# A change to a kernel

A Trainium2 kernel in raw Bass. Each change is traced through the code before it is run; then its result is given, and at the end why.

## The inputs

From the reference program:

~~~python
kernel_name = 'mk_decoder_preln_d4_seqx_r4_38baa7'
~~~

The reference program's inputs, by name, type and shape:

~~~text
x: float32 [16, 128, 256]
ctx_768: float32 [16, 128, 192]
L0_attn_Wq: float32 [256, 256]
L0_attn_bq: float32 [256]
L0_attn_Wk: float32 [256, 256]
L0_attn_bk: float32 [256]
L0_attn_Wv: float32 [256, 256]
L0_attn_bv: float32 [256]
L0_attn_Wo: float32 [256, 256]
L0_attn_bo: float32 [256]
L0_xattn_Wq: float32 [256, 256]
L0_xattn_bq: float32 [256]
L0_xattn_Wk: float32 [192, 256]
L0_xattn_bk: float32 [256]
L0_xattn_Wv: float32 [192, 256]
L0_xattn_bv: float32 [256]
L0_xattn_Wo: float32 [256, 256]
L0_xattn_bo: float32 [256]
L0_xattn_ln_gamma: float32 [256]
L0_xattn_ln_beta: float32 [256]
L0_ffn_Wr: float32 [256, 32]
L0_ffn_br: float32 [32]
L0_ffn_Wg_s: float32 [256, 128]
L0_ffn_bg_s: float32 [128]
L0_ffn_Wu_s: float32 [256, 128]
L0_ffn_bu_s: float32 [128]
L0_ffn_Wd_s: float32 [128, 256]
L0_ffn_bd_s: float32 [256]
L0_ffn_Wg: float32 [32, 256, 128]
L0_ffn_bg: float32 [32, 128]
L0_ffn_Wu: float32 [32, 256, 128]
L0_ffn_bu: float32 [32, 128]
L0_ffn_Wd: float32 [32, 128, 256]
L0_ffn_bd: float32 [32, 256]
L1_attn_W_q: float32 [256, 256]
L1_attn_W_k: float32 [256, 256]
L1_attn_W_v: float32 [256, 256]
L1_attn_W_o: float32 [256, 256]
L1_attn_centers: float32 [16, 64, 16]
L1_attn_log_scales: float32 [16, 64]
L1_attn_amplitudes: float32 [16, 64]
L1_xattn_Wq: float32 [256, 1024]
L1_xattn_Wk: float32 [192, 1024]
L1_xattn_Wv: float32 [192, 1024]
L1_xattn_Wo: float32 [1024, 256]
L1_xattn_bo: float32 [256]
L1_ffn_w_gate: float32 [1024, 256]
L1_ffn_w_up: float32 [1024, 256]
L1_ffn_w_down: float32 [256, 1024]
L2_attn_norm_w: float32 [256]
L2_attn_out_w_blk: float32 [256, 512]
L2_attn_out_b_blk: float32 [256]
L2_attn_f_in_w: float32 [1288, 256]
L2_attn_f_conv_w: float32 [768, 4]
L2_attn_f_conv_b: float32 [768]
L2_attn_f_dt_bias: float32 [8]
L2_attn_f_A_log: float32 [8]
L2_attn_f_D: float32 [8]
L2_attn_f_gnorm_w: float32 [512]
L2_attn_f_out_w: float32 [256, 512]
L2_attn_b_in_w: float32 [1288, 256]
L2_attn_b_conv_w: float32 [768, 4]
L2_attn_b_conv_b: float32 [768]
L2_attn_b_dt_bias: float32 [8]
L2_attn_b_A_log: float32 [8]
L2_attn_b_D: float32 [8]
L2_attn_b_gnorm_w: float32 [512]
L2_attn_b_out_w: float32 [256, 512]
L2_xattn_Wq: float32 [256, 512]
L2_xattn_Wk: float32 [192, 512]
L2_xattn_Wv: float32 [192, 512]
L2_xattn_Wout: float32 [512, 256]
L2_xattn_bout: float32 [256]
L2_ffn_Wg: float32 [256, 8]
L2_ffn_W1: float32 [8, 256, 512]
L2_ffn_W2: float32 [8, 512, 256]
L3_attn_proj_w: float32 [256, 256]
L3_attn_proj_b: float32 [256]
L3_attn_wq: float32 [16, 16, 16]
L3_attn_wk: float32 [16, 16, 16]
L3_xattn_Wq: float32 [256, 512]
L3_xattn_Wk: float32 [192, 512]
L3_xattn_Wv: float32 [192, 512]
L3_xattn_Wo: float32 [512, 256]
L3_xattn_bo: float32 [256]
L3_ffn_W_fc: float32 [1024, 256]
L3_ffn_b_fc: float32 [1024]
L3_ffn_A_fc: float32 [16, 256]
L3_ffn_B_fc: float32 [1024, 16]
L3_ffn_W_proj: float32 [256, 1024]
L3_ffn_b_proj: float32 [256]
L3_ffn_A_proj: float32 [16, 1024]
L3_ffn_B_proj: float32 [256, 16]
~~~

## The kernel

This version passes the check below. Parts that the changes do not touch are left out, as marked.

~~~python
from contextlib import ExitStack, contextmanager
import itertools
from itertools import count
import numpy as np
import concourse.bass as bass
from concourse import mybir
F32 = mybir.dt.float32
BF16 = mybir.dt.bfloat16
I32 = mybir.dt.int32
ALU = mybir.AluOpType
ACT = mybir.ActivationFunctionType
AX = mybir.AxisListType
# ... lines 13 to 16 left out
GROUP = 4
GROUPS = BATCH // GROUP
GT = GROUP * SEQ
TOKENS = BATCH * SEQ
# ... lines 21 to 31 left out
        self.side, self.coming, self.issued, self.mine = "left", [], [0, 0], 1
@contextmanager
def phase(k, title, signals):
# ... lines 35 to 38 left out
    with ExitStack() as stack:
        sems = {}
        for number, name in zip(mine, signals.split()):
            sems[name] = stack.enter_context(nc.semaphore(f"{title}{k.count}_{name}", num=number))
# ... lines 43 to 92 left out
        self.engine, self.sem, self.count = engine, sem, 0
# ... lines 94 to 132 left out
    for _, _, _, engine, _ in jobs:
# ... lines 134 to 137 left out
        rows, columns = jobs[n][:2]
# ... lines 139 to 196 left out
def feature_jobs(dst, weights, source, rows, width, bias=None, n0=0):
# ... lines 198 to 203 left out
def token_pairs(k, source, rows, j, weights, columns, bias=None):
# ... lines 205 to 208 left out
def residual_jobs(k, g, source, tiles, weights, bias=None):
    jobs = []
    for j in range(GROUP):
        x = k.x[:, bass.ds(g * GROUP + j, 1), :]
# ... lines 213 to 218 left out
        last = nc.vector.bn_stats(k.stats[:, j, :], source(j))
    link(last)
    for j in range(GROUP):
        last = nc.vector.bn_aggr(k.moments[:, j, :], k.stats[:, j, :])
# ... lines 223 to 228 left out
def norm_part(k, g, dst, banks=(0, 1), all_tokens=None):
    nc = k.nc
    part = Part("norm", "step measured rooted normed turned")
    def source(j):
        return k.x[:, bass.ds(g * GROUP + j, 1), :].rearrange("p o d -> p (o d)")
    @part.vector
    def _(dve, s):
# ... lines 236 to 244 left out
        if all_tokens is not None:
            nc.vector.tensor_copy(all_tokens[:, 1, bass.ds(g * GT, GT)], k.ps[:, banks[1], :])
# ... lines 247 to 256 left out
    def _(act, s):
# ... lines 258 to 261 left out
        if all_tokens is not None:
            nc.scalar.activation(all_tokens[:, 0, bass.ds(g * GT, GT)], k.ps[:, banks[0], :], ACT.Copy)
# ... lines 264 to 271 left out
def sb(k, stack, name, shape, dtype=F32):
    k.names += 1
    return stack.enter_context(k.nc.sbuf_tensor(f"{name}_{k.names}", shape, dtype, side=k.side))
# ... lines 275 to 293 left out
def l0_attn(k):
# ... lines 295 to 297 left out
    with ExitStack() as stack:
# ... lines 299 to 305 left out
        side = sb(k, stack, "side", [P, 2])
# ... lines 307 to 358 left out
        with phase(k, "attention", names) as (block, s_):
# ... lines 360 to 524 left out
            def _(act):
# ... lines 526 to 539 left out
                def take_job(job):
# ... lines 541 to 546 left out
                    elif kind == "k":
# ... lines 548 to 558 left out
                for s in slots:
# ... lines 560 to 574 left out
                    elif step is not None and step >= 2:
# ... lines 576 to 594 left out
def cross_attention(k, layer, heads, wo_name, bo_name, kept=None):
# ... lines 596 to 601 left out
    with ExitStack() as stack:
# ... lines 603 to 655 left out
        with phase(k, "cross", names) as (block, s_):
# ... lines 657 to 668 left out
            def _(pe):
                done = {"double": 0, "project": 0, "xturn": 0}
                def double_took(job):
# ... lines 672 to 675 left out
                    elif half:
# ... lines 677 to 854 left out
            def _(act):
# ... lines 856 to 897 left out
                for s in slots:
# ... lines 899 to 914 left out
                    elif step in (2, 3):
# ... lines 916 to 937 left out
class Kept:
    JOBS = [(kind, g, i) for g in range(GROUPS) for kind in ("keys", "values") for i in range(2)]
    PIECES = 3 * len(JOBS)
    def __init__(self, k, stack, layer, ring):
# ... lines 942 to 945 left out
        self.made, self.took = (stack.enter_context(nc.semaphore(f"{layer}_{m}")) for m in ("made", "took"))
        self.stored = [stack.enter_context(nc.semaphore(f"{layer}_stored{r}")) for r in range(ring)]
# ... lines 948 to 994 left out
def l0_xattn(k):
# ... lines 996 to 998 left out
    LENGTHS, OUTER, INNER = slice(0, 2 * GROUP), slice(2 * GROUP, 3 * GROUP), slice(3 * GROUP, 4 * GROUP)
    with ExitStack() as stack:
# ... lines 1001 to 1006 left out
        side = sb(k, stack, "side", [P, 2])
# ... lines 1008 to 1037 left out
        def jobs_of(s):
            g, jj = group_of(s), step_of(s)
            first, second, late = (), (), []
            if in_group(g):
                if jj < 2:
                    first, second = ("qk", g, 2 * jj), ("qk", g, 2 * jj + 1)
                elif jj == 2:
# ... lines 1045 to 1072 left out
        with phase(k, "attention", names) as (block, s_):
# ... lines 1074 to 1082 left out
            def _(pe):
# ... lines 1084 to 1100 left out
                def make(job):
# ... lines 1102 to 1111 left out
                    elif kind == "qk":
# ... lines 1113 to 1119 left out
                    elif kind == "v":
# ... lines 1121 to 1295 left out
            def _(act):
# ... lines 1297 to 1310 left out
                def take_job(job):
# ... lines 1312 to 1317 left out
                    elif kind == "k":
# ... lines 1319 to 1383 left out
def l0_ffn(k):
    nc = k.nc
    E, TOP, INNER = 32, 8, 128
    COLS = 2 * KD * INNER + DIM
    n = "L0_ffn_"
    SIZES = (4, 8, 4)
    FIRST = (0, 4, 12)
    CHUNKS = ((0,), (1, 2), (3,))
    TILES = [t * TOP + E - 1 for t in SIZES]
    BEGIN = [sum(TILES[:g]) for g in range(3)]
# ... lines 1394 to 1399 left out
    with ExitStack() as stack:
# ... lines 1401 to 1404 left out
        before = sb(k, stack, "before", [P, P])
# ... lines 1406 to 1413 left out
        rows = sb(k, stack, "rows", [P, BATCH, DIM])
# ... lines 1415 to 1420 left out
        top, total = sb(k, stack, "top", [P, 8, TOP]), sb(k, stack, "total", [P, 8])
        which, which_now = sb(k, stack, "which", [P, 8, TOP], mybir.dt.uint32), sb(k, stack, "which_now", [P, 8 * TOP])
        mine, slots = sb(k, stack, "mine", [P, E * 8]), sb(k, stack, "slots", [P, E * 8])
        is_it = sb(k, stack, "is_it", [P, GROUP * TOP, E])
        full, spare = sb(k, stack, "full", [P, E], I32), sb(k, stack, "spare", [P, E])
        ends, bases = sb(k, stack, "ends", [P, 3, E]), sb(k, stack, "bases", [P, 3, E])
        place = sb(k, stack, "place", [P, GROUP * TOP])
        index = sb(k, stack, "index", [P, FIRST[2], TOP], mybir.dt.uint32)
        share = sb(k, stack, "share", [P, FIRST[2], TOP])
        behind = sb(k, stack, "behind", [3 * E, max(TILES)])
        one_hot = sb(k, stack, "one_hot", [3 * E, ALL], BF16)
        owner = sb(k, stack, "owner", [1, ALL], I32)
        bias_parts = sb(k, stack, "bias_parts", [3 * E, DIM], BF16)
        tile_in = sb(k, stack, "tile_in", [P, 4, DIM])
        tileT = sb(k, stack, "tileT", [P, 2, DIM])
        gate, hidden, hiddenT = (sb(k, stack, m, [P, 2, INNER]) for m in ("gate", "hidden", "hiddenT"))
        tile_out = k.normed
        def index_of(tiles):
            if tiles.start >= FIRST[2]:
                return k.last_index[:, tiles.start - FIRST[2]:tiles.stop - FIRST[2], :]
            return index[:, tiles, :]
        def share_of(g):
            return k.last_share[:, :, :] if g == 2 else share[:, FIRST[g]:FIRST[g] + SIZES[g], :]
        def gate_bank(u):
            return k.ps[:, 2 + u % 2, 0:DIM]
        def hidden_bank(u):
            return k.ps[:, 4, sl(u % 2)]
        def out_bank(u):
            return k.ps[:, 5 + u % 2, 0:DIM]
        def turned_bank(m):
            return k.ps[:, m % 2, 0:DIM]
        JOBS = (("x", 0, 0), ("x", 0, 1), ("route", 0), ("rank", 0), ("shift", 0), ("own", 0), ("choose", 0),
                ("x", 1, 0), ("x", 1, 1), ("x", 2, 0), ("x", 2, 1), ("route", 1),
                ("rank", 1), ("shift", 1), ("own", 1), ("choose", 1), ("choose", 2), ("x", 3, 0), ("x", 3, 1), ("route", 2),
                ("rank", 2), ("shift", 2), ("own", 2), ("choose", 3))
        LATE = JOBS[-7:]
        LATE_AT = dict(zip(LATE, (1, 2, 4, 16, 24, 32, 38)))
        LATE_PIECES = (6, 8, 10, 12, 14, 18, 20, 22, 24, 28, 34)
        BANK = {"route": 7, "rank": 7, "shift": 0, "own": 0}
        LATE_BANK = 7
        TAKER = {"x": "act", "route": "act", "choose": "act", "rank": "dve", "shift": "dve", "own": "dve"}
        def bank_of(job):
            if job in LATE:
                return LATE_BANK
            if job[0] in BANK:
                return BANK[job[0]]
            return job[2] if job[0] == "x" else job[1] % 2
        def taken(job):
            return TAKER[job[0]], sum(TAKER[j[0]] == TAKER[job[0]] for j in JOBS[:JOBS.index(job) + 1])
        def job_before(job):
            same = [j for j in JOBS[:JOBS.index(job)] if bank_of(j) == bank_of(job)]
            return same[-1] if same else None
        def is_tile(u):
            return 0 <= u < ALL
        def group_of(m):
            return sum(m >= at for at in BEGIN) - 1
        def scatter_at(g, j):
            return (0, max(0, j - 6), BEGIN[1] + 2 + j)[g]
        def gather_at(g, j):
            return (BEGIN[1] + 36 + j, BEGIN[2] + 6 + j * 3 // 4)[g]
        COMBINED = {}
        for g in range(2):
            for t in range(FIRST[g], FIRST[g] + SIZES[g]):
                at = gather_at(g, TOP * (t - FIRST[g]) + TOP - 1) + 4
                if at + 2 < ALL:
                    for c in range(TOP):
                        COMBINED.setdefault(at + c // 3, []).append((t, c))
        LEFT = sorted(set(range(FIRST[2])) - {t for pieces in COMBINED.values() for t, _ in pieces})
        names = ("weighted split measured rooted normed step act_took dve_took made marked weighed padded indexed upped silued "
                 "multiplied hidden_turned hidden_copied downed out_taken tile_turned tile_copied combined read0 read1 read2 read3")
        with phase(k, "experts", names) as (block, s), ExitStack() as more:
            for r in range(4):
                s[f"wrote{r}"] = more.enter_context(nc.semaphore(f"experts_wrote{r}"))
            def job_taken(engine, job):
                by, at = taken(job)
                engine.wait_ge(s[f"{by}_took"], at)
            def job_made(engine, job):
                engine.wait_ge(s["made"], JOBS.index(job) + 1)
            @block.sync
            def _(sp):
                fetch_next(k, sp)
                sp.dma_start(experts[:, E, :], k.w[n + "experts"][:, E, :]).then_inc(s["weighted"], 16)
                for part in range(4):
                    at = slice(8 * part, 8 * part + 8)
                    sp.dma_start(experts[:, at, :], k.w[n + "experts"][:, at, :]).then_inc(s["weighted"], 16)
                for m in range(ALL + 7):
                    if m < ALL:
                        g = group_of(m)
                        if m == BEGIN[g]:
                            sp.wait_ge(k.scattered[g], 16 * TOP * SIZES[g])
                        if m >= 4:
                            sp.wait_ge(s["tile_turned"], m - 3)
                        sp.dma_start(tile_in[:, m % 4, :], rows_dram[g][sl(m - BEGIN[g]), :]).then_inc(s[f"read{m % 4}"], 16)
                    if m >= 7:
                        j = m - 7
                        g = group_of(j)
                        sp.wait_ge(s["out_taken"], j + 1)
                        sp.dma_start(back_dram[g][sl(j - BEGIN[g]), :], tile_out[:, j % 4, :]).then_inc(s[f"wrote{j % 4}"], 16)
                for r in range(4):
                    sp.wait_ge(s[f"wrote{r}"], 16 * len(range(r, ALL, 4)))
            @block.gpsimd
            def _(pool):
                pool.wait_ge(k.zeroed, 16 * len(rows_dram))
                for g in range(3):
                    for chunk in CHUNKS[g]:
# ... lines 1526 to 1533 stand in the diff
                    pool.wait_ge(k.scattered[g], 16 * TOP * SIZES[g])
                for g in range(2):
                    for r in range(4):
                        pool.wait_ge(s[f"wrote{r}"], 16 * len(range(r, BEGIN[g] + TILES[g], 4)))
                    for t in range(FIRST[g], FIRST[g] + SIZES[g]):
                        if t >= 2:
# ... lines 1540 to 1545 stand in the diff
            def _(pe):
                expert_of = {}
                def make(job):
                    kind, i = job[0], job[1]
                    bank = k.ps[:, bank_of(job), :]
                    if job_before(job):
                        job_taken(pe, job_before(job))
                    if kind == "x":
                        kt = job[2]
                        pe.wait_ge(s["normed"], GROUP * i + GROUP)
                        for j in range(GROUP):
                            last = nc.tensor.transpose(bank[:, sl(j)], rows[:, GROUP * i + j, sl(kt)], k.ident[:, :])
                    elif kind == "route":
                        if i == 0:
                            landed(k, pe)
                        for j in range(SIZES[i]):
                            chunk = CHUNKS[i][j // GROUP]
                            if j % GROUP == 0:
                                job_taken(pe, ("x", chunk, 1))
                            out = bank[:, sl(j, E)]
                            nc.tensor.matmul(out, k.ones[0:1, :], br[0:1, :], start=True, stop=False)
                            for kt in range(KD):
                                last = nc.tensor.matmul(out, xT[chunk][:, kt, sl(j % GROUP)], wr[:, kt, :], start=False, stop=kt == KD - 1)
                    elif kind == "rank":
                        width = E * SIZES[i]
                        pe.wait_ge(s["marked"], i + 1)
                        nc.tensor.matmul(bank[:, 0:width], before[:, :], mine[:, 0:width], start=True, stop=True)
                        last = nc.tensor.matmul(bank[:, 256:256 + width], k.ones[:, :], mine[:, 0:width], start=True, stop=True)
                    elif kind == "shift":
                        job_taken(pe, ("rank", i))
                        nc.tensor.transpose(bank[0:3 * E, 0:P], ends[:, :, :].rearrange("p a e -> p (a e)"), k.ident[:, :])
                        last = nc.tensor.transpose(bank[0:3 * E, P:2 * P], bases[:, :, :].rearrange("p a e -> p (a e)"), k.ident[:, :])
                    elif kind == "own":
                        last = nc.tensor.matmul(bank[0:1, 256:256 + TILES[i]], k.ones[0:E, 0:1], behind[0:E, 0:TILES[i]], start=True, stop=True)
                    else:
                        pe.wait_ge(s["weighed"], (0, 1, 1, 2)[i] + 1)
                        for j in range(GROUP):
                            last = nc.tensor.transpose(bank[0:E + 1, sl(j)], chosen[:, GROUP * (i == 2) + j, :], k.ident[:, :])
                    last.then_inc(s["made"], 1)
                def weight(u, at, width):
                    if not is_tile(u):
                        return experts[:, E, at:at + width]
                    return experts[:, bass.ds(expert_of[u], 1), at:at + width].rearrange("p o d -> p (o d)")
                def turn(m):
                    if m == 0:
                        for job in (("choose", 2), ("own", 1)):
                            job_taken(pe, job)
                    if m % BATCHED == 0:
                        count = min(BATCHED, ALL - m)
                        if m <= BEGIN[2] < m + count:
                            job_taken(pe, ("own", 2))
                        _, values = nc.values_load_multi_w_load_instructions(
                            owner[0:1, m:m + count], engines=[mybir.EngineType.PE], min_val=0, max_val=E - 1,
                            skip_runtime_bounds_check_because="the owners are clamped to the last expert")
                        expert_of.update({m + j: value for j, value in enumerate(values)})
                    pe.wait_ge(s[f"read{m % 4}"], 16 * (m // 4 + 1))
                    if m >= 2:
                        pe.wait_ge(s["tile_copied"], m - 1)
                    for kt in range(KD):
                        last = nc.tensor.transpose(turned_bank(m)[:, sl(kt)], tile_in[:, m % 4, sl(kt)], k.ident[:, :])
                    last.then_inc(s["tile_turned"], 1)
                def up(u):
                    if u >= 2:
                        pe.wait_ge(s["multiplied"], u - 1)
                    t = u - ALL
# ... lines 1611 to 1626 left out
                def down(u):
                    if u >= 2:
                        pe.wait_ge(s["out_taken"], u - 1)
# ... lines 1630 to 1649 left out
            def _(act):
# ... lines 1651 to 1654 left out
                def take_job(job):
# ... lines 1656 to 1660 left out
                    elif kind == "route":
                        if i >= 1:
                            act.wait_ge(s["weighed"], i)
                        out = affinity[:, 0:SIZES[i], :].rearrange("p t e -> p (t e)")
                        source, function = bank[:, 0:E * SIZES[i]], ACT.Sigmoid
# ... lines 1666 to 1695 left out
            def _(dve):
# ... lines 1697 to 1727 left out
                def mark(g):
                    T = SIZES[g]
# ... lines 1730 to 1742 left out
                    v.tensor_copy(which_now[:, 0:T * TOP], which[:, 0:T, :].rearrange("p t c -> p (t c)"))
# ... lines 1744 to 1747 left out
                    v.tensor_tensor(share_of(g), top[:, 0:T, :], total[:, 0:T].unsqueeze(2).broadcast_to([P, T, TOP]), ALU.mult)
# ... lines 1749 to 1752 left out
                def find(g, half):
                    now = which_now[:, sl(half, GROUP * TOP)].unsqueeze(2).broadcast_to([P, GROUP * TOP, E])
                    link(v.tensor_tensor(is_it[:, :, :], now, numbers[:, :].unsqueeze(1).broadcast_to([P, GROUP * TOP, E]), ALU.is_equal))
                def rank(g):
                    T = SIZES[g]
# ... lines 1758 to 1778 left out
                    for half, chunk in enumerate(CHUNKS[g]):
                        if half:
                            find(g, half)
                        mine_now = mine_slots.rearrange("p (e t) -> p t e", e=E)[:, sl(half, GROUP), :].unsqueeze(2).broadcast_to([P, GROUP, TOP, E])
# ... lines 1783 to 1788 left out
                def own(g):
# ... lines 1790 to 1793 left out
                    v.scalar_tensor_tensor(one_hot[:, BEGIN[g]:BEGIN[g] + count], tile_number[:, 0:count], bank[0:3 * E, P:P + 1],
# ... lines 1795 to 1797 left out
                    v.tensor_scalar(owner[0:1, BEGIN[g]:BEGIN[g] + count], bank[0:1, 256:256 + count], float(E - 1), None, ALU.min).then_inc(s["dve_took"], 1)
                def take(u):
                    dve.wait_ge(s["downed"], u + 1)
                    if is_tile(u):
                        if u >= 4:
                            dve.wait_ge(s[f"wrote{u % 4}"], 16 * (u // 4))
                        v.tensor_copy(tile_out[:, u % 4, :], out_bank(u)).then_inc(s["out_taken"], 1)
                    else:
                        t = u - ALL
                        v.tensor_tensor(k.x[:, t, :], out_bank(u), k.x[:, t, :], ALU.add).then_inc(s["out_taken"], 1)
# ... lines 1808 to 1817 left out
                def combine(t, c):
                    if c == 0:
                        dve.wait_ge(k.gathered[t % 2], 16 * TOP * (t // 2 + 1))
                    last = v.scalar_tensor_tensor(k.x[:, t, :], rows[:, TOP * (t % 2) + c, :], share[:, t, c:c + 1], k.x[:, t, :], ALU.mult, ALU.add)
                    if c == TOP - 1:
# ... lines 1823 to 1848 left out
                for t in LEFT:
                    for c in range(TOP):
                        combine(t, c)
def l2_ffn(k):
    nc = k.nc
    n = "L2_ffn_"
    E, INNER, TOP = 8, 512, TOKENS // 8
    M = INNER // P
    COLS = KD * INNER + M * DIM
    TILES = BATCH + E - 1
# ... lines 1859 to 1862 left out
    with ExitStack() as stack:
# ... lines 1864 to 1866 left out
        same, earlier, before, inner, order = (sb(k, stack, m, [P, P]) for m in ("same", "earlier", "before", "inner", "order"))
# ... lines 1868 to 1872 left out
        rows = sb(k, stack, "rows", [P, BATCH, DIM])
# ... lines 1874 to 1922 left out
        with phase(k, "route", names) as (block, s), ExitStack() as more:
            for m in names2.split():
                s[m] = more.enter_context(nc.semaphore(f"experts_{m}"))
            @block.sync
            def _(sp):
# ... lines 1928 to 1930 left out
                for i in range(TILES + 4):
                    if i < TILES:
                        if i == 0:
                            sp.wait_ge(k.scattered[3], 16 * BATCH)
# ... lines 1935 to 1943 left out
            def _(pool):
                pool.wait_ge(s["normed"], BATCH)
                pool.wait_ge(s["indexed"], 1)
                for t in range(BATCH):
                    nc.gpsimd.indirect_dma_start(rows_dram[:, :], bass.IndirectOffsetOnAxis(index[:, t:t + 1], 0), rows[:, t, :], None).then_inc(k.scattered[3], 16)
                pool.wait_ge(k.scattered[3], 16 * BATCH)
            @block.tensor
            def _(pe):
# ... lines 1952 to 2003 left out
                def weight(i, at, width):
                    return experts[:, bass.ds(expert_of[i], 1), at:at + width].rearrange("p o d -> p (o d)")
# ... lines 2006 to 2061 left out
            def _(dve):
# ... lines 2063 to 2075 left out
                link(v.memset(counts[:, :], float(TOP)))
# ... lines 2077 to 2086 left out
                for i in range(STEPS):
# ... lines 2088 to 2092 left out
                    link(v.scalar_tensor_tensor(passed[:, :], count_bank, float(TOP), candidate[:, :].bitcast(F32), ALU.is_ge, ALU.mult))
# ... lines 2094 to 2098 left out
                link(v.tensor_scalar(need[:, :], above_bank, -1.0, float(TOP), ALU.mult, ALU.add))
# ... lines 2100 to 2152 left out
def l3_ffn(k):
    nc = k.nc
    INNER, RANK = 1024, 16
# ... lines 2156 to 2353 left out
def l1_attn(k):
# ... lines 2355 to 2360 left out
    with ExitStack() as stack:
# ... lines 2362 to 2376 left out
        TOP, LAST = 8, BATCH - GROUP
        expert_rows = sb(k, stack, "expert_rows", [P, 2, TOP, DIM])
# ... lines 2379 to 2412 left out
        with phase(k, "affinity", names) as (block, s):
# ... lines 2414 to 2428 left out
            def _(pe):
# ... lines 2430 to 2461 left out
                def make(job):
# ... lines 2463 to 2471 left out
                    elif kind in "qk":
# ... lines 2473 to 2477 left out
                    elif kind == "v":
# ... lines 2479 to 2482 left out
                    elif kind == "pool":
# ... lines 2484 to 2489 left out
                    elif kind == "project":
# ... lines 2491 to 2516 left out
            def _(act):
# ... lines 2518 to 2540 left out
                for g in SLOTS:
                    for work in slot_work(g):
                        if work[0] == "round":
                            raise_round(work)
                        elif "act" in takers(work):
# ... lines 2546 to 2552 left out
            def _(dve):
# ... lines 2554 to 2569 left out
                            v.tensor_tensor(key_centers[rows, t, :], centers[rows, t, :], key_scales[rows, R * t + r, :], ALU.mult)
                            last = v.tensor_tensor(key_where[rows, t, :], where[rows, t, :], key_scales[rows, R * t + r, :], ALU.mult)
                    dve.wait_ge(s["summed"], 1)
                    v.tensor_tensor(shift[:, :].rearrange("p (t r) -> p r t", t=T), lengths, scales[:, :].rearrange("p (t r) -> p r t", t=T), ALU.mult)
                    link(last)
                    for t in range(T):
                        half = slice(R * t, R * t + R)
                        last = v.tensor_tensor(key_scales[:, half, :], key_lengths[:, :, t, :], key_scales[:, half, :], ALU.mult)
                    link(last)
                    link(v.tensor_copy(shift_parts[:, :, :], key_scales[:, :, :]))
                    link(v.tensor_tensor(rest[:, :, :], key_scales[:, :, :], shift_parts[:, :, :], ALU.subtract))
                    link(v.tensor_copy(shift_parts[64:P, :, :], rest[64:P, :, :]))
                    link(v.tensor_tensor(key_scales[96:P, :, :], rest[96:P, :, :], shift_parts[96:P, :, :], ALU.subtract))
                    v.tensor_copy(shift_parts[96:P, :, :], key_scales[96:P, :, :]).then_inc(s["prepared"], 1)
                def cap(work):
                    _, kind, g, t = work
                    at = ROUNDS.index(work)
                    for half in range(2):
                        dve.wait_ge(s["exped"], R * at + 2 * half + 2)
                        tile = (near_k if kind == "k" else near_q)[:, R * t + 2 * half:R * t + 2 * half + 2, :]
                        v.tensor_scalar(tile, tile, 1.0, None, ALU.min).then_inc(s["capped"], 2)
                def row(g, j):
                    return k.x[:, GROUP * g + j, :]
                def measure(g):
                    for j in range(GROUP):
                        last = v.bn_stats(k.stats[:, j, :], row(g, j))
                    link(last)
                    for j in range(GROUP):
                        last = v.bn_aggr(k.moments[:, j, :], k.stats[:, j, :])
                    link(last)
                    if g:
                        dve.wait_ge(s["rooted"], g)
                    link(v.tensor_scalar(k.rstd[:, :], k.moments[:, :, 1], LN_EPS, None, ALU.add))
                    v.reciprocal(k.rstd[:, :], k.rstd[:, :]).then_inc(s["measured"], 1)
                def norm(g):
                    dve.wait_ge(s["rooted"], g + 1)
                    if g:
                        job_made(dve, ("x", g - 1, KD - 1))
                    for j in range(GROUP):
                        last = v.tensor_scalar(k.normed[:, j, :], row(g, j), k.moments[:, j, 0:1], k.rstd[:, j:j + 1], ALU.subtract, ALU.mult)
                    last.then_inc(s["normed"], 1)
                def take(job):
                    kind, g, i = job
                    job_made(dve, job)
                    source = bank(job)
                    if kind == "v":
                        last = v.tensor_copy(values[g % 2][:, i, :, 0:D], source[:, 0:DIM].rearrange("p (h d) -> p h d", d=D))
                    elif kind == "project":
                        last = v.tensor_tensor(row(g, i), source[:, 0:DIM], row(g, i), ALU.add)
                    elif kind == "pool":
                        for side in range(2):
                            rows = sl(side, C)
                            found = source[rows, 0:2 * VW * PAIRS].rearrange("p (a d) -> p a d", d=2 * VW)
                            by = amplitude[rows, :].unsqueeze(2).broadcast_to([C, PAIRS, D])
                            v.tensor_tensor(pooled[rows, i, :, sl(side, D)], found[:, :, VW * side:VW * side + D], by, ALU.mult)
                            last = v.tensor_tensor(sums[rows, i, :, sl(side, D)],
                                                   found[:, :, VW * side + D:VW * side + VW].broadcast_to([C, PAIRS, D]), by, ALU.mult)
                    elif kind == "sum":
                        last = v.tensor_scalar(share[:, i, :], source, 1e-6, None, ALU.add)
                    else:
                        link(v.reciprocal(share[:, i, :], share[:, i, :]))
                        last = v.tensor_tensor(oT[:, i, :], source, share[:, i, :], ALU.mult)
                    last.then_inc(s["dve_took"], 1)
                    if kind == "sum":
                        job_taken(dve, job)
                def combine(i, c):
                    t = LAST + i
                    if c == 0:
                        dve.wait_ge(k.gathered[t % 2], 16 * TOP * (t // 2 + 1))
                    last = v.scalar_tensor_tensor(k.x[:, t, :], expert_rows[:, i % 2, c, :], k.last_share[:, i, c:c + 1], k.x[:, t, :], ALU.mult, ALU.add)
                    if c == TOP - 1:
                        last.then_inc(s["combined"], 1)
                    else:
                        link(last)
                for g in SLOTS:
                    later = g + 2 if 0 <= g + 2 < GROUPS else None
                    steps = [] if later is None else [norm, measure]
                    for work in slot_work(g):
                        if len(steps) == 2 and work[0] in ("pool", "v", "x"):
                            steps.pop()(later)
                        if len(steps) == 1 and work[0] in ("v", "x"):
                            steps.pop()(later)
                        if work[0] == "round":
                            cap(work)
                            at = ROUNDS.index(work)
                            if at < 2 * GROUP:
                                for c in range(TOP // 2):
                                    combine(at // 2, at % 2 * (TOP // 2) + c)
                            if at == 2 * GROUP - 1:
                                dve.wait_ge(s["combined"], GROUP)
                        elif work[0] == "x" and work == ("x", 0, 0):
                            prepare()
                        elif "dve" in takers(work):
                            if work == ("v", 0, 0):
                                dve.wait_ge(s["cleared"], 4)
                            take(work)
            @block.gpsimd
            def _(pool):
                for t in range(2):
                    nc.gpsimd.memset(values[t][:, :, :, :], 1.0).then_inc(s["cleared"], 1)
                nc.gpsimd.memset(pooled[:, :, :, :], 0.0).then_inc(s["cleared"], 1)
                nc.gpsimd.memset(sums[:, :, :, :], 0.0).then_inc(s["cleared"], 1)
                for job in COPIES:
                    kind, g, i = job
                    job_taken(pool, job)
                    rows, found = (qT, q2) if kind == "q" else (kT, k2)
                    nc.gpsimd.tensor_tensor(found[g % 2][:, i, :], rows[g % 2][:, i, :], rows[g % 2][:, i, :], ALU.mult).then_inc(s["squared"], 1)
                    for last in {3: (0, 1), 6: (2,), 7: (3,)}.get(COPIES.index(job), ()):
# ... lines 2678 to 2683 stand in the diff
    nc = k.nc
    INNER = 1024
    M = INNER // P
    CHUNK = 512
    HALVES = INNER // CHUNK
    UNITS = GROUP * HALVES
    DEEP = 3
    n = "L1_ffn_"
    with ExitStack() as stack:
        wg, a = weights(k, stack, n + "w_gate", KD, INNER)
        yield a
        wu, b = weights(k, stack, n + "w_up", KD, INNER)
        wd, c = weights(k, stack, n + "w_down", M, DIM)
        ternary = [sb(k, stack, f"ternary{i}", [P, 2 * INNER], BF16) for i in range(3)]
        size = sb(k, stack, "size", [P, 3, 3])
        identb = sb(k, stack, "identb", [P, P], BF16)
        rows = [sb(k, stack, "rows", [P, GROUP, INNER]) for _ in range(2)]
        junk = rows[1][:, 0:2, :].rearrange("p a b -> p (a b)")
        gate = sb(k, stack, "gate", [P, DEEP, CHUNK])
        rounded_x = sb(k, stack, "rounded_x", [P, GROUP, DIM], BF16)
        xTb = [sb(k, stack, "xTb", [P, KD, GT], BF16) for _ in range(2)]
        rounded = [sb(k, stack, "rounded", [P, GROUP, INNER], BF16) for _ in range(2)]
        hiddenT = sb(k, stack, "hiddenT", [P, M, GT], BF16)
        peak, inverse = sb(k, stack, "peak", [P, GROUP]), sb(k, stack, "inverse", [P, GROUP])
        factor = [sb(k, stack, "factor", [P, 2, GROUP]) for _ in range(2)]
        down_factor = [sb(k, stack, "down_factor", [P, GROUP]) for _ in range(2)]
        flat = [w[:, :, :].rearrange("p a b -> p (a b)") for w in (wg, wu, wd)]
        kept = k.kept["L2_xattn"]
        kept_tables = kept.tables_in(wg)
        staging = wu[:, :, :].rearrange("p r (n c) -> p r n c", n=2)
        def kept_in(slot):
            return range(4 * slot, 4 * slot + 4) if slot < GROUPS else ()
        def kept_banks(job):
            if job % 2 == 0:
                return [k.ps[:, n, :] for n in (6, 7)]
            u = UNITS * (job // 4) + UNITS - DEEP
            return [gate_bank(u), up_bank(u)]
        def jobs_of(slot):
            if slot < 0:
                return [("x", 0)]
            jobs = [("x", slot + 1)] if slot + 1 < GROUPS else []
            if slot == 0:
                jobs.append(("spread",))
            if slot >= 1:
                jobs += [("hidden", slot - 1, i) for i in range(M // 2)] + [("down", slot - 1, i) for i in range(GROUP // 2)]
            return jobs
        JOBS = [job for slot in range(-1, GROUPS + 1) for job in jobs_of(slot)]
        TAKER = {"x": "act", "hidden": "act", "spread": "dve", "down": "dve"}
        def bank(job):
            return k.ps[:, 6 + JOBS.index(job) % 2, :]
        def gate_bank(u):
            return k.ps[:, u % DEEP, :]
        def up_bank(u):
            return k.ps[:, DEEP + u % DEEP, :]
        names = ("late_up late_down late_context step summed summed_up summed_down spread ternary measured rooted rounded_x made act_took dve_took "
                 "gated upped silued multiplied scaled rounded rounded_last")
        with phase(k, "ternary", names) as (block, s):
            def job_made(engine, job):
                engine.wait_ge(s["made"], JOBS.index(job) + 1)
            def job_taken(engine, job):
                by = TAKER[job[0]]
                engine.wait_ge(s[f"{by}_took"], sum(TAKER[j[0]] == by for j in JOBS[:JOBS.index(job) + 1]))
            @block.sync
            def _(sp):
                for name, pairs in (("late_up", b), ("late_down", c)):
                    for dst, src in pairs:
                        sp.dma_start(dst, src).then_inc(s[name], 16)
# ... lines 2751 to 2758 left out
            def _(pe):
# ... lines 2760 to 2771 left out
                def make(job):
# ... lines 2773 to 2785 left out
                    elif job[0] == "spread":
                        pe.wait_ge(s["summed_down"], 1)
                        last = nc.tensor.matmul(out[:, 0:1], k.ones[:, :], size[:, 2, 0:1], start=True, stop=True)
                    elif job[0] == "hidden":
# ... lines 2790 to 2987 left out
def l2_attn(k):
    nc = k.nc
    INNER, STATE, HEADS, WIDTH, TAPS = 512, 128, 8, 64, 4
# ... lines 2991 to 2996 left out
    with ExitStack() as stack:
# ... lines 2998 to 3096 left out
        with phase(k, "scan", names) as (block, s):
# ... lines 3098 to 3102 left out
            def _(pe):
# ... lines 3104 to 3148 left out
                def pair_bank(u, i):
                    use = 9 * u + i
                    if use >= 2:
# ... lines 3152 to 3154 left out
                        elif at <= GROUP:
# ... lines 3156 to 3203 left out
                def leave(u, j):
                    if j >= 2:
                        need(pe, "added", GROUP * u + j - 1)
                    elif is_unit(u + 1):
# ... lines 3208 to 3465 left out
def l3_attn(k):
# ... lines 3467 to 3477 left out
    with ExitStack() as stack:
# ... lines 3479 to 3489 left out
        with ExitStack() as inner:
# ... lines 3491 to 3497 left out
            with phase(k, "split", names) as (block, s):
# ... lines 3499 to 3557 left out
                def _(dve):
# ... lines 3559 to 3589 left out
                    def combine(g):
                        dve.wait_ge(k.gathered[2 + g], 16 * GROUP)
# ... lines 3592 to 3650 left out
                def _(pool):
                    for r in range(4):
                        pool.wait_ge(k.wrote[r], 16 * len(range(r, k.tiles_back, 4)))
                    for t in range(BATCH):
                        nc.gpsimd.indirect_dma_start(expert_rows[:, t, :], None, k.expert_back[:, :],
                                                     bass.IndirectOffsetOnAxis(k.place_back[:, t:t + 1], 0)).then_inc(k.gathered[2 + t // GROUP], 16)
# ... lines 3657 to 3914 left out
        rows = sl(h % 8, 16)
# ... lines 3916 to 3923 left out
        w[n + m] = i[n + m].T
    n = "L2_attn_"
    w[n + "norm_w"], w[n + "out_b"] = columns(i[n + "norm_w"]), np.repeat(row(i[n + "out_b_blk"]), P, axis=0)
    one = np.zeros((2, 3, 8, 2, 8), np.float32)
    for number in range(2):
        one[number, :, :, number, :] = np.eye(8)
    w[n + "select"] = np.repeat(one.reshape(48, 16, 1), P, axis=2)
    for name, source in (("A", "A_log"), ("dt_bias", "dt_bias")):
        w[n + name] = np.repeat(np.concatenate([row(i[f"{n}{d}_{source}"]) for d in "fb"], axis=1), P, axis=0)
    for number, d in enumerate("fb"):
        m = n + d + "_"
        w[m + "in_w"], w[m + "out_w"] = i[m + "in_w"].T, i[m + "out_w"]
        w[m + "block_w"] = i[n + "out_w_blk"][:, sl(number, DIM)].T
        w[m + "gnorm_w"], w[m + "conv_b"] = columns(i[m + "gnorm_w"]), columns(i[m + "conv_b"])
        w[m + "conv_w"] = i[m + "conv_w"].reshape(6, P, 4).transpose(1, 0, 2)
        w[m + "D"] = columns(np.repeat(i[m + "D"], 64))
        w[m + "mask"] = np.tri(P, dtype=np.float32).T if d == "f" else np.tri(P, dtype=np.float32)
    n = "L3_attn_"
    w[n + "proj_w"] = i[n + "proj_w"].T
    w[n + "proj_b"], w[n + "proj_b_all"] = columns(i[n + "proj_b"]), np.repeat(row(i[n + "proj_b"]), P, axis=0)
    for m in ("wq", "wk"):
        blocks = np.zeros((2, P, P), np.float32)
        for h in range(16):
            blocks[h // 8, sl(h % 8, 16), sl(h % 8, 16)] = i[n + m][h]
        w[n + m] = blocks.reshape(2 * P, P)
def layers(k):
    stages = [l0_attn(k), l0_xattn(k), l0_ffn(k), l1_attn(k), cross_attention(k, "L1_xattn", 16, "L1_xattn_Wo", "L1_xattn_bo"),
              l1_ffn(k), l2_attn(k), cross_attention(k, "L2_xattn", 8, "L2_xattn_Wout", "L2_xattn_bout", k.kept["L2_xattn"]), l2_ffn(k), l3_attn(k),
              cross_attention(k, "L3_xattn", 8, "L3_xattn_Wo", "L3_xattn_bo", k.kept["L3_xattn"]), l3_ffn(k)]
    k.coming = next(stages[0])
    first_loads(k)
    for i, stage in enumerate(stages):
        k.mine = i % 2
        k.due = k.issued[k.mine]
        if i + 1 < len(stages):
            k.side = ("right", "left")[i % 2]
            k.coming = next(stages[i + 1])
        k.side = ("left", "right")[i % 2]
        next(stage, None)
def first_loads(k):
    w = k.w
    x = w["x"].rearrange("b t d -> t b d")
    with phase(k, "load", "loaded") as (block, s):
        @block.sync
        def _(sp):
            first = [(k.x[:, 0:GROUP, :], x[:, 0:GROUP, :]), (k.ident[:, :], w["ident"]), (k.ones[:, :], w["ones"])]
            for dst, src in first:
                sp.dma_start(dst, src).then_inc(s["loaded"], 16)
            rest = [(k.x[:, sl(g, GROUP), :], x[:, sl(g, GROUP), :]) for g in range(1, GROUPS)]
            rest += [(k.ctxT[:, 0, :], w["ctxT"][0:P, :]), *((k.ctxT[sl(n, CTX - P), 1, :], w["ctxT"][P:CTX, :]) for n in range(2))]
            k.coming = k.coming + rest
            fetch_next(k, sp)
            sp.wait_ge(s["loaded"], 16 * len(first))
def build(nc, w, out):
    with ExitStack() as stack:
        k = Core(nc, w)
        free = sorted(nc.free_semaphores)[-2 * SIGNALS:]
        k.banks = (free[:SIGNALS], free[SIGNALS:])
        k.ps = stack.enter_context(nc.psum_tensor("ps", [P, 8, 512], F32))
        k.x = sb(k, stack, "x", [P, BATCH, DIM])
        k.ctxT = sb(k, stack, "ctxT", [P, 2, TOKENS])
        k.zeros = sb(k, stack, "zeros", [P, DIM])
        k.routed = [nc.dram_tensor(f"routed_rows{g}", (t * P, DIM), F32, kind="Internal").ap() for g, t in enumerate((63, 95, 63))]
        k.zeroed = stack.enter_context(nc.semaphore("zeroed"))
        k.scattered = [stack.enter_context(nc.semaphore(f"scattered{g}")) for g in range(4)]
        k.scan = {m: stack.enter_context(nc.semaphore(f"scan_{m}")) for m in (
            "took_raw normed_x pool_step weighted mixed skipped multiplied squared square_sums meant scaled left added".split())}
        k.kept = {layer: Kept(k, stack, layer, ring) for layer, ring in (("L2_xattn", 2), ("L3_xattn", 4))}
        k.gathered = [stack.enter_context(nc.semaphore(f"gathered{r}")) for r in range(6)]
        k.xT = sb(k, stack, "xT", [P, KD, GT])
        k.normed = sb(k, stack, "normed", [P, GROUP, DIM])
        k.ident = sb(k, stack, "ident", [P, P])
        k.ones = sb(k, stack, "ones", [P, P])
        k.stats = sb(k, stack, "stats", [P, GROUP, 6])
        k.moments = sb(k, stack, "moments", [P, GROUP, 2])
        k.rstd = sb(k, stack, "rstd", [P, GROUP])
        k.last_index = sb(k, stack, "last_index", [P, GROUP, 8], mybir.dt.uint32)
        k.last_share = sb(k, stack, "last_share", [P, GROUP, 8])
        k.place_back = sb(k, stack, "place_back", [P, BATCH], mybir.dt.uint32)
        k.share_back = sb(k, stack, "share_back", [P, BATCH])
        k.wrote = [stack.enter_context(nc.semaphore(f"wrote{r}")) for r in range(4)]
        k.loaded = [stack.enter_context(nc.semaphore(f"tables_loaded{i}")) for i in range(2)]
        k.out = out
        layers(k)
def pad_heads(a, axis):
    a = np.moveaxis(a, axis, -1)
    b = np.zeros(a.shape[:-1] + (16, PAD), a.dtype)
    b[..., :16] = a.reshape(a.shape[:-1] + (16, 16))
    return np.ascontiguousarray(np.moveaxis(b.reshape(a.shape[:-1] + (16 * PAD,)), -1, axis))
def columns(b):
    return np.ascontiguousarray(b.reshape(-1, P).T)
def row(b):
    return b.reshape(1, -1)
def padded(a):
    return np.concatenate([a, np.zeros((P - len(a), a.shape[1]), a.dtype)])
def wo_order(a, heads, width):
    per = P // width
    order = [(u // per * 4 + i) * per + u % per for u in range(heads // 4) for i in range(4)]
    return a.reshape(heads, width, -1)[order].reshape(heads * width, -1)
def lay_out(i):
    i = {n: np.asarray(a) for n, a in i.items()}
    w = {"x": i["x"], "ctxT": i["ctx_768"].reshape(TOKENS, CTX).T,
         "ident": np.eye(P, dtype=np.float32), "ones": np.ones((P, P), np.float32)}
    future = (np.arange(P)[None, :] > np.arange(P)[:, None]).astype(np.int32)
    w["future"] = np.repeat(future[:, None, :], 4, axis=1)
    n = "L0_attn_"
    for m in "qkvo":
        w[n + "W" + m] = i[n + "W" + m]
    w[n + "bq"], w[n + "bk"] = columns(i[n + "bq"]), columns(i[n + "bk"])
    for m in ("bv", "bo"):
        w[n + m] = np.repeat(row(i[n + m]), P, axis=0)
    w["side"] = np.tile(np.repeat(np.eye(2, dtype=np.float32), 16, axis=0), (4, 1))
    for n in ("L1_xattn_", "L2_xattn_", "L3_xattn_"):
        for m in ("Wq", "Wk", "Wv", "Wo", "Wout", "bo", "bout"):
            if n + m in i:
                w[n + m] = i[n + m] if m[0] == "W" else np.repeat(row(i[n + m]), P, axis=0)
            if n + m in i and m in ("Wo", "Wout"):
                w[n + m] = wo_order(i[n + m], len(i[n + m]) // 64, 64)
    lay_out_rest(i, w)
    return {n: np.ascontiguousarray(a) for n, a in w.items()}
def kernel(**inputs):
    import concourse.bacc as bacc
    from concourse.bass_utils import run_bass_kernel_spmd
    arrays = {f"in_{n}": a for n, a in lay_out(inputs).items()}
    nc = bacc.Bacc("TRN2", target_bir_lowering=False, num_devices=1)
    w = {n[3:]: nc.dram_tensor(n, a.shape, mybir.dt.from_np(a.dtype), kind="ExternalInput").ap() for n, a in arrays.items()}
    out = nc.dram_tensor("out_0_dram", (BATCH, SEQ, DIM), F32, kind="ExternalOutput").ap()
    build(nc, w, out)
    return run_bass_kernel_spmd(nc, [arrays], core_ids=[0]).results[0]["out_0_dram"]
~~~

## The check

Each version is built for the chip and then run in the instruction-level simulator with its race detector on. The run must end, and the outputs must be finite and agree with the reference within bounds. A version can fail by a data race, a semaphore race, a deadlock, NaN or inf, wrong values, a read of memory that it has not written, or a refusal by the build. The simulator fills memory that was never written with NaN and refuses most reads of bytes that still belong to an earlier tile.

## Change 1, to the kernel above

~~~diff
--- before.py
+++ after.py
@@ -1526,8 +1526,11 @@
                         pool.wait_ge(s["indexed"], chunk + 1)
                         for t in range(GROUP * chunk, GROUP * chunk + GROUP):
                             for c in range(TOP):
+                                at = TOP * (t - FIRST[g]) + c
                                 if g:
-                                    pool.wait_ge(s["out_taken"], scatter_at(g, TOP * (t - FIRST[g]) + c))
+                                    pool.wait_ge(s["out_taken"], scatter_at(g, at))
+                                if at >= 2:
+                                    pool.wait_ge(k.scattered[g], 16 * (at - 1))
                                 nc.gpsimd.indirect_dma_start(rows_dram[g][:, :], bass.IndirectOffsetOnAxis(index_of(slice(t, t + 1))[:, 0, c:c + 1], 0),
                                                              rows[:, t, :], None).then_inc(k.scattered[g], 16)
                 for g in range(3):
@@ -1540,6 +1543,8 @@
                             pool.wait_ge(s["combined"], t - 1)
                         for c in range(TOP):
                             pool.wait_ge(s["out_taken"], gather_at(g, TOP * (t - FIRST[g]) + c))
+                            if c >= 2:
+                                pool.wait_ge(k.gathered[t % 2], 16 * (TOP * (t // 2) + c - 1))
                             nc.gpsimd.indirect_dma_start(rows[:, TOP * (t % 2) + c, :], None, back_dram[g][:, :],
                                                          bass.IndirectOffsetOnAxis(index[:, t, c:c + 1], 0)).then_inc(k.gathered[t % 2], 16)
             @block.tensor
@@ -2678,6 +2683,8 @@
                         if last >= 2:
                             pool.wait_ge(s["combined"], last - 1)
                         for c in range(TOP):
+                            if c >= 2:
+                                pool.wait_ge(k.gathered[last % 2], 16 * (TOP * ((LAST + last) // 2) + c - 1))
                             nc.gpsimd.indirect_dma_start(expert_rows[:, last % 2, c, :], None, k.last_rows[:, :],
                                                          bass.IndirectOffsetOnAxis(k.last_index[:, last, c:c + 1], 0)).then_inc(k.gathered[last % 2], 16)
 def l1_ffn(k):
~~~

### Trace

1. Hunks, in order.
   - Hunk 1 (`l0_ffn`, pool): names `at` and, from `at >= 2`, adds `pool.wait_ge(k.scattered[g], 16 * (at - 1))` before each scatter from `rows[:, t, :]` to `rows_dram[g]`.
   - Hunk 2 (same block): from `c >= 2`, adds a wait on `k.gathered[t % 2]` before each gather from `back_dram[g]` into `rows`.
   - Hunk 3 (`l1_attn`, pool): the same on `k.gathered[last % 2]`, before gathers from `k.last_rows` into `expert_rows`.
   - No buffer, bank, shape or operand changes.

2. Names in hunk 1. `at` is assigned inside `def _(pool)`, so it is local there and hides nothing that function reads. `scatter_at(g, at)` receives the old expression. For g = 1, chunks 1 and 2 give t = 4..11 with `FIRST[1]` = 4, so `at` runs 0..63 without a gap. For g = 2, t = 12..15 gives 0..31. This closes.

3. Can a hunk 1 wait be unreachable? Before the scatter numbered `at`, exactly `at` scatters have been issued, for a total of 16·at on completion. The wait asks for 16·(at−1). At `at` = 2 it asks 16 of a possible 32; at 40, 624 of 640; at 63 (g = 1), 992 of 1008. DMAs already issued need nothing further from Pool, so no cycle forms here. The final `16 * TOP * SIZES[g]` is unchanged.

4. Which increments can meet a hunk 1 wait? Take g = 0.
   - Scatters 0 and 1 are issued back to back, with no wait between them on `k.scattered[0]`, both with `.then_inc(k.scattered[g], 16)`.
   - The wait for 16 then stands with both in flight. Scatter 0 may have given all 16; or scatter 1 may have given 16; or each may have given some.
   - The Trainium skill, on the DMA semaphore's increment of 16, says that the engines finish independently, that two DMAs in flight on one semaphore can fill each other's count, and that each in-flight slot needs its own semaphore. It also says that DMAs on one queue do not finish in order.
   - So sharing the Pool queue does not close this. Value 16 does not name scatter 0.

5. Does the next trip repair it? At `at` = 3 the wait is for 32, with scatters 0, 1 and 2 issued, at most 48. All of 0 and 1, or parts of all three, can meet it. A middle trip, `at` = 20, asks 304 with 320 possible. Every such wait has one DMA more outstanding than it counts. No other printed wait between two scatters asks for the full issued total: `s["indexed"]` concerns index readiness, and `s["out_taken"]` concerns DVE. The ambiguity remains, from the first group's third scatter.

6. Do the old waits have this shape? `pool.wait_ge(k.scattered[g], 16 * TOP * SIZES[g])` asks for the whole total of the group, so only one set of increments meets it. DVE's `16 * TOP * (t // 2 + 1)` on `k.gathered[t % 2]` also takes everything issued: gathers for t+2 wait on `combined` ≥ t+1, which is raised after tile t is combined. Reads and writes of tiles use `read0..3` and `wrote0..3`, one per slot. The new waits are of another kind.

7. Hunk 2 counts. Tile 0, c = 2 asks 16·1 with two gathers issued (32 possible). Tile 4, c = 2 asks 16·(16+1) = 272 with 18 issued (288). Tile 11, c = 7 asks 16·(40+6) = 736 with 47 issued (752). The base 8·(t//2) agrees with six tiles per parity. It is reachable, but again the last two or more gathers share the count. Each gather writes its own `rows` slot, and DVE still waits for the full eight, so no data access depends on the ambiguous count.

8. Hunk 3 counts. `LAST` = 12, so last = 0 and 1 give base 8·6 = 48 and last = 2 and 3 give 56. These agree with the 48 gathers per parity left by `l0_ffn`. At last = 0, c = 2 the wait is 784 with 800 possible: the same shape. `LAST` is visible in the enclosing function.

9. Could the data be hurt? The added waits only delay Pool. Scatters go to `rows_dram`, whose readers wait for full totals, and sources `rows[:, t, :]` stay guarded by the old final waits. Values, space and bounds are untouched.

10. Weighing. Counts are reachable and data stays protected by the full waits, so deadlock and wrong values are not forecast. The fault met first is `k.scattered[0]` ≥ 16 at `at` = 2, which scatter 0 or scatter 1 can meet; it stands on every schedule, because nothing orders the two completions. The `gathered` waits repeat it later. The forecast is a report of a semaphore race.

Verdict before the run: it fails with a semaphore race (chance of passing: 13 in 100).

### Result

The version failed with a semaphore race.

~~~text
SemaphoreRace: Pool (I-6288) waits for semaphore $101 scattered0 >= 16, which can be met by Pool (I-6282) (incremented it to 16) and also by Pool (I-6285) (incremented it to 32): on hardware the wait may pass after either.
~~~

## Trying a fix

Step 4 found this fault: scattered0 >= 16 is the wait at `at` = 2, with I-6282 and I-6285 likely scatters 0 and 1. Waiting at even counts for everything issued removes the choice and keeps two in flight per semaphore. Steps 7 and 8's gather waits need the same.

~~~diff
--- before.py
+++ after.py
@@ -1530,6 +1530,6 @@
                                 if g:
                                     pool.wait_ge(s["out_taken"], scatter_at(g, at))
-                                if at >= 2:
-                                    pool.wait_ge(k.scattered[g], 16 * (at - 1))
+                                if at >= 2 and at % 2 == 0:
+                                    pool.wait_ge(k.scattered[g], 16 * at)
                                 nc.gpsimd.indirect_dma_start(rows_dram[g][:, :], bass.IndirectOffsetOnAxis(index_of(slice(t, t + 1))[:, 0, c:c + 1], 0),
                                                              rows[:, t, :], None).then_inc(k.scattered[g], 16)
@@ -1544,6 +1544,6 @@
                         for c in range(TOP):
                             pool.wait_ge(s["out_taken"], gather_at(g, TOP * (t - FIRST[g]) + c))
-                            if c >= 2:
-                                pool.wait_ge(k.gathered[t % 2], 16 * (TOP * (t // 2) + c - 1))
+                            if c >= 2 and c % 2 == 0:
+                                pool.wait_ge(k.gathered[t % 2], 16 * (TOP * (t // 2) + c))
                             nc.gpsimd.indirect_dma_start(rows[:, TOP * (t % 2) + c, :], None, back_dram[g][:, :],
                                                          bass.IndirectOffsetOnAxis(index[:, t, c:c + 1], 0)).then_inc(k.gathered[t % 2], 16)
@@ -2684,6 +2684,6 @@
                             pool.wait_ge(s["combined"], last - 1)
                         for c in range(TOP):
-                            if c >= 2:
-                                pool.wait_ge(k.gathered[last % 2], 16 * (TOP * ((LAST + last) // 2) + c - 1))
+                            if c >= 2 and c % 2 == 0:
+                                pool.wait_ge(k.gathered[last % 2], 16 * (TOP * ((LAST + last) // 2) + c))
                             nc.gpsimd.indirect_dma_start(expert_rows[:, last % 2, c, :], None, k.last_rows[:, :],
                                                          bass.IndirectOffsetOnAxis(k.last_index[:, last, c:c + 1], 0)).then_inc(k.gathered[last % 2], 16)
~~~

Each new wait now asks for exactly the increments already issued: 32 at `at` = 2, 16·(48 + 2) = 800 at the first gather wait of `l1_attn`. Later increments are issued behind the wait, so they cannot meet it. A base that is too high would deadlock, but 48 gathers per parity agree with it. Buffers and semaphores stay the same. The remaining risk is a hidden fault in left-out lines, which seems small. Chance of passing: 93 in 100.

The patched version passed the check.

The pass confirms that the patched lines hold no race for the checker, with 64 and 32 scatters as well as the gathers; no hunk was tested alone, and nothing was run on a chip. For the check the patch cures the fault, with more order than needed: it also waits for the newer DMA, so each pair drains before the next starts. The rolling overlap is given up.

## Why change 1 failed

The rule that decides is that a wait for at least a count is sound when an increment it does not count is ordered after the wait, or after the increments that it does count. Here the newer scatter is ordered after neither. The Trainium skill, on DMA semaphores, gives the reason: the engines finish independently. Before the change, readers and Pool waited for `16 * TOP * SIZES[g]` and the full gather totals, which also kept the data safe under the ambiguous waits.

On a chip. Only the checker objects to this; by the code and the pages no harm to the result on a chip follows (not run).

The trace in hindsight. Steps 4 and 5 decided it and hold. The counts recompute: 624 of 640 at `at` = 40, 992 of 1008 at 63, 272 of 288 at tile 4, 736 of 752 at tile 11, 784 of 800 in `l1_attn`.

The failing run settles only that the first such wait is refused. The repeats on `k.gathered` in steps 7 and 8 are not in its message; the patched version turns both into full counts, so no run shows them refused. Step 6 on `combined` in `l0_ffn` leaned partly on a left-out increment, without effect on the verdict.

To carry over. When a pacing wait is added between DMAs on one semaphore, compare its value with all increments issued so far; if it asks for less, and nothing orders the uncounted DMAs after the ones it counts, an uncounted one can meet it. Then wait for the full issued count or give each in-flight slot its own semaphore.
